# A change to a kernel

A Trainium2 kernel in raw Bass. Each change is traced through the code before it is run; then its result is given, and at the end why.

## The inputs

The reference program's inputs, by name, type and shape:

~~~text
L0_attn_x: float32 [8, 512, 256]
L0_attn_qw: float32 [256, 256]
L0_attn_qb: float32 [256]
L0_attn_kw: float32 [256, 256]
L0_attn_vw: float32 [256, 256]
L0_attn_vb: float32 [256]
L0_attn_ow: float32 [256, 256]
L0_attn_ob: float32 [256]
L0_attn_lna_w: float32 [256]
L0_attn_lnb_w: float32 [256]
L0_attn_lnc_w: float32 [16]
L0_attn_lnd_w: float32 [16]
L0_attn_lqw: float32 [16, 16]
L0_attn_lqb: float32 [16]
L0_attn_lkw: float32 [16, 16]
L0_attn_lkb: float32 [16]
L0_attn_lvw: float32 [16, 16]
L0_attn_lvb: float32 [16]
L0_ffn_router_weight: float32 [32, 256]
L0_ffn_router_bias: float32 [32]
L0_ffn_gate_w: float32 [32, 128, 256]
L0_ffn_up_w: float32 [32, 128, 256]
L0_ffn_down_w: float32 [32, 256, 128]
L0_ffn_shared_gate_w: float32 [256, 256]
L0_ffn_shared_up_w: float32 [256, 256]
L0_ffn_shared_down_w: float32 [256, 256]
~~~

## The kernel

This version passes the check below. Parts that the changes do not touch are left out, as marked.

~~~python
from contextlib import ExitStack
import numpy as np
import concourse.bass as bass
from concourse import mybir
F32 = mybir.dt.float32
BF16 = mybir.dt.bfloat16
I32 = mybir.dt.int32
U16 = mybir.dt.uint16
U32 = mybir.dt.uint32
ALU = mybir.AluOpType
ACT = mybir.ActivationFunctionType
AX = mybir.AxisListType
P = 128
BATCH, CTX, D = 8, 512, 256
HEADS, HD = 16, 16
ROWS = 16
TOKENS = BATCH * CTX
TT = TOKENS // P
REST = (CTX - ROWS) // ROWS
E, I, TOPK = 32, 128, 4
GROUPS, GSIZE, TOPG = 4, 8, 2
PAIRS = TOKENS * TOPK
KC = D // P
EPS = 1e-5
MASKED = -1e30
ITERATIONS = 3
DIFF_LIMIT, DIFF_FACTOR = 0.01, 0.1
ROUTE_SCALE = 2.5
SLOT_TILES = 160
assert (PAIRS + E * (P - 1)) // P <= SLOT_TILES
GROUPS_OF_TILES = [(1, 9), (9, 17), (17, 25), (25, 32)]
CODE = 0x800
HOTS = 8
N_CONSTS = 27
STEPS = 14
WEIGHT_PARTS = 2 * TOPK + 2
EXPERTS_AT = [0, 1, 2, 3, 4, 7, 8, 9, 10, 11]
SHARED_AT = [5, 12]
FED_AT = sorted(EXPERTS_AT + SHARED_AT)
DONE_AT = sorted(EXPERTS_AT + [s + 1 for s in SHARED_AT])
NEXP, NFED = len(EXPERTS_AT), len(FED_AT)
BODIES = SLOT_TILES // NEXP
RING = 5
LAG = 2
EIDS = 12
assert BODIES * len(SHARED_AT) == TT and NEXP % RING == 0
ATT_STEPS = 4 + 6 * ITERATIONS - 1 + 3
LOGIT_STEPS = [4 + 6 * it + 2 for it in range(ITERATIONS)]
TILES_AT = [0, 0, 4, 4, 8, 3, 3, 3, 3, 3] + [0] * (ATT_STEPS - 10)
ROUTED_AT = 9
assert sum(TILES_AT) == TT - 1 and TILES_AT[ROUTED_AT]
ROOTS = [1, 1, GROUPS_OF_TILES[0], GROUPS_OF_TILES[1], HEADS, GROUPS_OF_TILES[2], GROUPS_OF_TILES[3],
         *[HEADS] * ITERATIONS, 1]
ROW_PARTS = [("lna", D), ("lnb", D), ("ob", D), ("lqb", HD), ("lkb", HD), ("lvb", HD), ("lnc", HD),
             ("lnd", HD), ("bias", E)]
ROW_AT = {}
for _name, _n in ROW_PARTS:
    ROW_AT[_name] = (sum(n for _, n in ROW_PARTS[:len(ROW_AT)]), _n)
ROW_LEN = sum(n for _, n in ROW_PARTS)
def counted(table, step):
    body, s = divmod(step, STEPS)
    return body * len(table) + sum(x < s for x in table)
def wait_count(eng, sem, body, per_body, offset):
    if isinstance(body, int):
        if body * per_body + offset > 0:
            eng.wait_ge(sem, body * per_body + offset)
    else:
        assert per_body + offset > 0
        eng.wait_ge(sem, body * per_body + offset)
def build_program(nc, x, qkvo, gate_up, down, sh_gate_up, sh_down, router, rows, cols, local, out,
                  tokens_dram, pairs_dram):
    ctx = ExitStack()
    with ctx:
        def sb(name, shape, dt=F32):
            return ctx.enter_context(nc.sbuf_tensor(name, shape, dt))
        def sem(name):
            return ctx.enter_context(nc.semaphore(name))
        bank = [ctx.enter_context(nc.psum_tensor(f"bank{i}", [P, 512], F32)) for i in range(8)]
        gu_w = sb("gu_w", [P, E, KC, 2 * I])
# ... lines 80 to 82 left out
        x_sb = sb("x_sb", [P, TT, D])
# ... lines 84 to 96 left out
        pair_at = sb("pair_at", [P, SLOT_TILES], I32)
        tok_at = sb("tok_at", [P, SLOT_TILES + RING], I32)
        eids = sb("eids", [1, BODIES, EIDS], I32)
        def row(name):
            a, n = ROW_AT[name]
            return row_sb[:, a:a + n]
        scratch = sb("scratch", [P, 4 * TOPK * D])
        def piece(k, n=1):
            return scratch[:, k * TT * E:(k + n) * TT * E]
        sc3 = piece(0).rearrange("p (t e) -> p t e", e=E)
        sel = piece(1)
        hot_b = piece(2, 2).bitcast(BF16).rearrange("p (k t e) -> p k t e", k=TOPK, e=E)
        load4 = scratch[:, :].rearrange("p (s k d) -> p s k d", s=4, k=TOPK)
        work = sb("work", [P, 3, TT * E])
        small = sb("small", [P, 7, TT * GROUPS])
        idxf = sb("idxf", [P, TT, TOPK])
        e_row = sb("e_row", [P, 8, E])
        code_u = sb("code_u", [P, TT * TOPK], U16)
        lower = sb("lower", [P, P], BF16)
# ... lines 116 to 122 left out
        def lb(k, n=1):
            return loopb[:, k * D:(k + n) * D]
# ... lines 125 to 139 left out
        stage_g = sb("stage_g", [P, NEXP], I32)
        stage_s = sb("stage_s", [P, NEXP], I32)
# ... lines 142 to 154 left out
        at_T = lb(10).rearrange("p (c t) -> p c t", c=KC)
        att_out = lb(11, 3).rearrange("p (i n) -> p i n", i=3)
        prob = lb(14, 2)
        probT = lb(16, 2).rearrange("p (j t) -> p j t", j=4)
        keys = att_mem[:, 8 * D:16 * D].rearrange("p (c h t) -> p c h t", c=KC, t=P)
        vals = lb(18, 4).rearrange("p (g n) -> p g n", g=4)
        hst = sb("hst", [P, 6, HEADS])
# ... lines 162 to 164 left out
        att_x_in = sem("att_x_in")
        x_in = [sem(f"x_in{g}") for g in range(len(GROUPS_OF_TILES))]
        small_in = sem("small_in")
        attw_in = sem("attw_in")
        expert_w_in = sem("expert_w_in")
        consts_made = sem("consts_made")
        var_ready = sem("var_ready")
        rstd_ready = sem("rstd_ready")
        norm_ready = sem("norm_ready")
        xn_ready = sem("xn_ready")
        xn_turned = sem("xn_turned")
        xnT_ready = sem("xnT_ready")
        logits_done = sem("logits_done")
        tok_stored = [sem(f"tok_stored{s}") for s in range(4)]
        att_dve = sem("att_dve")
        att_pe = sem("att_pe")
        att_exp = sem("att_exp")
        dve_seq = sem("dve_seq")
        pool_seq = sem("pool_seq")
        scores_done = sem("scores_done")
        hot_ready = sem("hot_ready")
# ... lines 186 to 193 left out
        gathered = [sem(f"gathered{k}") for k in range(RING)]
        scattered = [sem(f"scattered{k}") for k in range(RING)]
        shared_in = [sem(f"shared_in{k}") for k in range(2)]
        staged = sem("staged")
# ... lines 198 to 200 left out
        silu_done = sem("silu_done")
        hid_ready = sem("hid_ready")
        hid_turned = sem("hid_turned")
        hidT_ready = sem("hidT_ready")
        y_done = sem("y_done")
        y_ready = sem("y_ready")
        pairs_in = [sem(f"pairs_in{s}") for s in range(4)]
        added = sem("added")
        tile_summed = sem("tile_summed")
        stored = sem("stored")
        turn_ps = [bank[0][:, 0:D].rearrange("p (c t) -> p c t", c=KC),
                   bank[1][:, 0:D].rearrange("p (c t) -> p c t", c=KC)]
        logit_ps = [bank[2], bank[3]]
        att_ps = bank[4:8]
# ... lines 215 to 217 left out
        pair_tiles = pairs_dram.rearrange("(p t k) d -> p t (k d)", t=TT, k=TOPK)
# ... lines 219 to 221 left out
        def _(sp):
            sp.dma_start(x_sb[:, 0, :], x[:, 0:ROWS, :]).then_inc(att_x_in, 16)
            sp.dma_start(row_sb[:, :], rows.to_broadcast([P, ROW_LEN])).then_inc(small_in, 16)
            sp.dma_start(rt_w[:, :, :], router).then_inc(small_in, 16)
            for g, (a, b) in enumerate(GROUPS_OF_TILES):
                sp.dma_start(x_sb[:, a:b, :].rearrange("p j d -> p (j d)"),
                             x_rest[:, :, (a - 1) * D:(b - 1) * D]).then_inc(x_in[g], 16)
            for n, t in enumerate(tile_order):
                if n == TT - 1:
                    for m in range(4):
                        e = slice(8 * m, 8 * m + 8)
                        sp.dma_start(gu_w[:, e], gate_up[:, e]).then_inc(expert_w_in, 16)
                    sp.dma_start(sgu_w[:, :, :, :], sh_gate_up).then_inc(expert_w_in, 16)
                    sp.dma_start(sdn_w[:, :, :], sh_down).then_inc(expert_w_in, 16)
                sp.wait_ge(xn_ready, n + 1)
                sp.dma_start(tok_tiles[:, t, :], xn[:, n % 4, :]).then_inc(tok_stored[n % 4], 16)
            sp.wait_ge(hot_ready, 2)
            for m in range(4):
                e = slice(8 * m, 8 * m + 8)
                sp.dma_start(dn_w[:, e], down[:, e]).then_inc(expert_w_in, 16)
            for s in range(4):
                sp.wait_ge(tok_stored[s], 16 * (TT // 4))
            sp.wait_ge(tables_ready, 1)
            for w in range(2):
                sp.dma_start(xs[:, w, :], tok_tiles[:, w, :]).then_inc(shared_in[w], 16)
            with sp.Fori(1, BODIES) as body:
                for w in range(2):
                    sp.wait_ge(x_turned, (body - 1) * NFED + counted(FED_AT, SHARED_AT[w]) + 1)
                    sp.dma_start(xs[:, w, :], tok_tiles[:, bass.ds(body * 2 + w, 1), :].rearrange("p a d -> p (a d)")
                                 ).then_inc(shared_in[w], 16)
            for k in range(RING):
                sp.wait_ge(scattered[k], 16 * (SLOT_TILES // RING))
            for t in range(TT):
                if t >= 4:
                    sp.wait_ge(tile_summed, t - 3)
                sp.dma_start(load4[:, t % 4].rearrange("p k d -> p (k d)"), pair_tiles[:, t, :]
                             ).then_inc(pairs_in[t % 4], 16)
        @block.gpsimd
        def _(pool):
            made = [0]
            def const(ins):
                made[0] += 1
                ins.then_inc(consts_made, 1)
                pool.wait_ge(consts_made, made[0])
# ... lines 266 to 269 left out
            rstds = [0]
            def inverse_root(what):
                rstds[0] += 1
                pool.wait_ge(var_ready, rstds[0])
                if what == HEADS:
                    pool.tensor_tensor(hst[:, 3, :], hst[:, 2, :], half[:, 0:HEADS], ALU.pow).then_inc(rstd_ready, 1)
                else:
                    a, b = (0, 1) if what == 1 else what
                    pool.tensor_tensor(rstd[:, a:b], var_e[:, a:b], half[:, a:b], ALU.pow).then_inc(rstd_ready, 1)
            inverse_root(ROOTS[0])
            inverse_root(ROOTS[1])
            const(pool.memset(ones_f[:, :], 1.0))
            const(pool.memset(ones_b[:, :], 1.0))
            for mask, n, width in ((head_mask, HEADS // 2, HD), (quad_mask, 4, 32)):
                const(pool.memset(mask[:, :], 1.0))
                const(pool.affine_select(mask[:, :], mask[:, :], [[-width, n]], ALU.is_ge, 0.0, base=0,
                                         channel_multiplier=1))
# ... lines 287 to 303 left out
            const(pool.iota(code_u[:, :], [[1, TT * TOPK]], base=CODE, channel_multiplier=TT * TOPK,
                            allow_small_or_imprecise_dtypes=True))
            const(pool.affine_select(lower[:, :], ones_b[:, :], [[1, P]], ALU.is_gt, 0.0, base=0,
                                     channel_multiplier=-1))
            const(pool.memset(tok_at[:, SLOT_TILES:], 0))
            assert made[0] == N_CONSTS
            for what in ROOTS[2:]:
                inverse_root(what)
            for s in range(4):
                pool.wait_ge(tok_stored[s], 16 * (TT // 4))
            pool.wait_ge(tables_ready, 1)
            def gather(k, index):
                pool.indirect_dma_start(out=xg[:, k, :], out_offset=None, in_=tokens_dram,
                                        in_offset=bass.IndirectOffsetOnAxis(ap=index, axis=0)
                                        ).then_inc(gathered[k], 16)
            for k in range(RING):
                gather(k, tok_at[:, k:k + 1])
            def wait_before_dma(sem_, body, per_body, offset):
                wait_count(pool, sem_, body, per_body, offset)
                if not isinstance(body, int):
                    pool.sem_inc(pool_seq, 1)
            def stage(body, h):
                for k in range(RING):
                    wait_count(pool, gathered[k], body, 16 * 2, 16 * h if not isinstance(body, int) or body else 0)
                    wait_count(pool, scattered[k], body, 16 * 2, 16 * (h - 1))
                if not isinstance(body, int):
                    pool.sem_inc(pool_seq, 1)
                at, first = h * RING, body * NEXP + h * RING
                pool.tensor_copy(stage_g[:, at:at + RING], tok_at[:, bass.ds(first + RING, RING)]).then_inc(staged, 1)
                pool.tensor_copy(stage_s[:, at:at + RING], pair_at[:, bass.ds(first, RING)]).then_inc(staged, 1)
            def scatter(body, u):
                back, column = divmod(u, NEXP)
                wait_before_dma(y_ready, body, NFED, counted(DONE_AT, back * STEPS + EXPERTS_AT[column]) + 1)
                pool.indirect_dma_start(out=pairs_dram,
                                        out_offset=bass.IndirectOffsetOnAxis(ap=stage_s[:, column:column + 1], axis=0),
                                        in_=yb[:, column % RING, :], in_offset=None, bounds_check=PAIRS - 1,
                                        oob_is_err=False).then_inc(scattered[column % RING], 16)
            def body_of(body, first, last):
                for u, step in enumerate(EXPERTS_AT):
                    k = u % RING
                    if u == 4 and not (isinstance(body, int) and body == 0):
                        stage(body, 1)
                    if u == 9 and not last:
                        stage(body + 1, 0)
                    if k == 0:
                        wait_before_dma(staged, body, 4, 2 + 2 * (u // RING))
                    if not (last and u >= NEXP - RING):
                        wait_before_dma(x_turned, body, NFED, counted(FED_AT, step) + 1)
                        gather(k, stage_g[:, u:u + 1])
                    if not (first and u < LAG):
                        scatter(body, u - LAG)
            stage(0, 0)
            stage(0, 1)
            body_of(0, True, False)
            with pool.Fori(1, BODIES - 1) as body:
                body_of(body, False, False)
            body_of(BODIES - 1, False, True)
            for u in range(NEXP - LAG, NEXP):
                scatter(BODIES - 1, u)
        @block.scalar
        def _(act):
            act.dma_start(w4[:, :, :, :], qkvo).then_inc(attw_in, 16)
            act.dma_start(col_sb[:, :], cols).then_inc(attw_in, 16)
            act.dma_start(local_sb[:, :, :], local).then_inc(attw_in, 16)
            def normalise(n, t):
                if n >= 4:
                    act.wait_ge(tok_stored[n % 4], 16 * (n // 4))
                    act.wait_ge(xn_turned, n - 3)
                act.activation(xn[:, n % 4, :], x_sb[:, t, :], ACT.Identity, bias=shift[:, t:t + 1],
                               scale=rstd[:, t:t + 1]).then_inc(xn_ready, 1)
            def keep_turned(n):
                act.wait_ge(xn_turned, n + 1)
                if n >= 2:
                    act.wait_ge(logits_done, n - 1)
                act.activation(xnT[:, n % 2], turn_ps[n % 2], ACT.Copy).then_inc(xnT_ready, 1)
            def scores(a, b):
                for h in range(2):
                    lo, hi = max(a, 16 * h), min(b, 16 * h + 16)
                    if lo < hi:
                        act.activation(sc3[:, lo:hi, :], logit_ps[h][:, (lo - 16 * h) * E:(hi - 16 * h) * E]
                                       .rearrange("p (t e) -> p t e", e=E), ACT.Sigmoid).then_inc(scores_done, 1)
            n = exps = 0
            for step, tiles in enumerate(TILES_AT):
                for _ in range(tiles):
                    t = tile_order[n]
                    for g, (a, b) in enumerate(GROUPS_OF_TILES):
                        if t == a:
                            act.wait_ge(norm_ready, g + 1)
                    normalise(n, t)
                    if n:
                        keep_turned(n - 1)
                    n += 1
                if step == ROUTED_AT:
                    keep_turned(n - 1)
                    act.wait_ge(logits_done, TT - 1)
                    scores(1, TT)
                if step in LOGIT_STEPS:
                    act.wait_ge(att_exp, 2 * exps + 1)
                    act.activation(prob, prob, ACT.Exp, scale=float(HD) ** -0.5).then_inc(att_exp, 1)
                    exps += 1
            act.wait_ge(norm_ready, len(GROUPS_OF_TILES) + 1)
            normalise(n, 0)
            keep_turned(n)
            act.wait_ge(logits_done, TT)
            scores(0, 1)
            def keep_x(body, step):
                f = counted(FED_AT, step)
                wait_count(act, x_turned, body, NFED, f + 1)
                prev = FED_AT[(f - 2) % NFED] + (1 if FED_AT[(f - 2) % NFED] in SHARED_AT else 0)
                wait_count(act, gu_done, body, STEPS, (f - 2) // NFED * STEPS + prev + 1)
                act.activation(xT[:, f % 2], turn_ps[f % 2], ACT.Copy).then_inc(xT_ready, 1)
            def gate(body, step):
                wait_count(act, gu_done, body, STEPS, step + 1)
                wait_count(act, hid_ready, body, STEPS, step - 1)
                act.activation(silu[:, step % 2], bank[2 + step % 2][:, 0:I], ACT.Silu).then_inc(silu_done, 1)
            def body_of(body, last):
                for step in range(STEPS):
                    gate(body, step)
                    if (step + 2) % STEPS in FED_AT and not (last and step + 2 >= STEPS):
                        keep_x(body, step + 2)
            act.wait_ge(tables_ready, 1)
            keep_x(0, 0)
            keep_x(0, 1)
            body_of(0, False)
            with act.Fori(1, BODIES - 1) as body:
                body_of(body, False)
            body_of(BODIES - 1, True)
            for g, (a, b) in enumerate([(0, 1), *GROUPS_OF_TILES]):
                act.wait_ge(tile_summed, b)
                if g == 0:
                    act.dma_start(out[:, 0:ROWS, :], x_sb[:, 0, :]).then_inc(stored, 16)
                else:
                    act.dma_start(out_rest[:, :, (a - 1) * D:(b - 1) * D],
                                  x_sb[:, a:b, :].rearrange("p j d -> p (j d)")).then_inc(stored, 16)
            act.wait_ge(stored, 16 * (1 + len(GROUPS_OF_TILES)))
        @block.tensor
        def _(pe):
            pe.wait_ge(consts_made, 3)
            pe.wait_ge(small_in, 32)
            def turn(n):
                pe.wait_ge(xn_ready, n + 1)
                if n >= 2:
                    pe.wait_ge(xnT_ready, n - 1)
                for c in range(KC):
                    ins = pe.transpose(turn_ps[n % 2][:, c, :], xn[:, n % 4, c * P:(c + 1) * P], ident[:, :])
                ins.then_inc(xn_turned, 1)
            def logits(n, t):
                pe.wait_ge(xnT_ready, n + 1)
                o = logit_ps[t // 16][:, (t % 16) * E:(t % 16 + 1) * E]
                for c in range(KC):
                    ins = pe.matmul(o, xnT[:, n % 2, c, :], rt_w[:, c, :], start=(c == 0), stop=(c == KC - 1),
                                    skip_group_check=True)
                ins.then_inc(logits_done, 1)
            step, turned = [0], [0]
            def after_dve():
                for _ in range(TILES_AT[step[0]]):
                    n = turned[0]
                    turn(n)
                    if n:
                        logits(n - 1, tile_order[n - 1])
                    turned[0] += 1
                if step[0] == ROUTED_AT:
                    logits(TT - 2, tile_order[TT - 2])
                step[0] += 1
                pe.wait_ge(att_dve, step[0])
            after_dve()
            pe.wait_ge(attw_in, 48)
            for m, src in enumerate((at_a, at_b)):
                for c in range(KC):
                    ins = pe.transpose(att_ps[0][:, (m * KC + c) * P:(m * KC + c + 1) * P],
                                       src[:, c * P:(c + 1) * P], ident[:, :])
            ins.then_inc(att_pe, 1)
            after_dve()
            for m, src in ((0, 0), (1, 1), (2, 1)):
                for c in range(KC):
                    for k in range(KC):
                        ins = pe.matmul(att_ps[1 + m][:, c * P:(c + 1) * P], w4[:, m, k, c * P:(c + 1) * P],
                                        inT[:, src, k, :], start=(k == 0), stop=(k == KC - 1))
            ins.then_inc(att_pe, 1)
            after_dve()
            for m, src in ((0, at_T), (1, at_d.rearrange("p (c t) -> p c t", c=KC))):
                for c in range(KC):
                    ins = pe.matmul(att_ps[m][:, c * P:(c + 1) * P], src[:, c, :],
                                    blockw[:, 1 + m].rearrange("p h d -> p (h d)"), start=True, stop=True)
            ins.then_inc(att_pe, 1)
            after_dve()
            for c in range(KC):
                ins = pe.transpose(att_ps[2][:, c * P:(c + 1) * P], at_a[:, c * P:(c + 1) * P], ident[:, :])
            for g in range(4):
                ins = pe.matmul(att_ps[(0, 3)[g // 2]][:, (g % 2) * D:(g % 2 + 1) * D],
                                spread[:, g].rearrange("p a t -> p (a t)"), at_b, start=True, stop=True)
            ins.then_inc(att_pe, 1)
            for it in range(ITERATIONS):
                after_dve()
                for c in range(KC):
                    ins = pe.matmul(att_ps[0][:, c * P:(c + 1) * P], q_cur[:, c, :],
                                    blockw[:, 0].rearrange("p h d -> p (h d)"), start=True, stop=True)
                ins.then_inc(att_pe, 1)
                after_dve()
                for c in range(KC):
                    ins = pe.transpose(att_ps[1][:, c * P:(c + 1) * P], at_a[:, c * P:(c + 1) * P], ident[:, :])
                ins.then_inc(att_pe, 1)
                after_dve()
                for g in range(4):
                    for c in range(KC):
                        ins = pe.matmul(att_ps[2][32 * g:32 * g + 32, c * D:(c + 1) * D],
                                        at_T[:, c, 32 * g:32 * g + 32],
                                        keys[:, c, :, 32 * g:32 * g + 32], start=True, stop=True)
                ins.then_inc(att_pe, 1)
                after_dve()
                for j in range(4):
                    ins = pe.transpose(att_ps[3][:, j * P:(j + 1) * P], prob[:, j * P:(j + 1) * P], ident[:, :])
                ins.then_inc(att_pe, 1)
                after_dve()
                for g in range(4):
                    for j in range(4):
                        ins = pe.matmul(att_ps[0][32 * g:32 * g + 32, 64 * j:64 * j + 64],
                                        probT[:, j, 32 * g:32 * g + 32], vals[:, g, 64 * j:64 * j + 64],
                                        start=True, stop=True)
                ins.then_inc(att_pe, 1)
                if it < ITERATIONS - 1:
                    after_dve()
                    for c in range(KC):
                        ins = pe.transpose(att_ps[1][:, c * P:(c + 1) * P],
                                           att_out[:, it, c * P:(c + 1) * P], ident[:, :])
                    ins.then_inc(att_pe, 1)
            after_dve()
            pe.matmul(att_ps[2][:, 0:1], ones_f[:, :], dsum[:, 0:1], start=True, stop=True).then_inc(att_pe, 1)
# ... lines 532 to 552 left out
            def codes(i, first=False, last=False):
                for b in range(2):
                    pe.wait_ge(pairs_hot, i * 2 + b + 1)
                    for h in range(HOTS):
                        ins = pe.matmul(bank[0][:, 0:SLOT_TILES], hotr[:, b, :, h], hotj[:, b, :, h],
                                        start=(first and b == h == 0), stop=(last and b == 1 and h == HOTS - 1))
                    ins.then_inc(pairs_used, 1)
# ... lines 560 to 598 left out
            def turn_hid(body, step):
                wait_count(pe, hid_ready, body, STEPS, step + 1)
                wait_count(pe, hidT_ready, body, STEPS, step - 1)
                pe.transpose(bank[4 + step % 2][:, 0:P], hid[:, step % 2], ident[:, :]).then_inc(hid_turned, 1)
            def down_of(body, step, eid):
# ... lines 604 to 614 left out
                ins.then_inc(y_done, 1)
            def body_of(body, first, last):
                src = (eids[0:1, body, 0:NEXP] if isinstance(body, int)
                       else eids[0:1, bass.ds(body, 1), 0:NEXP].rearrange("p a n -> p (a n)"))
                _, ids = nc.values_load_multi_w_load_instructions(
                    src, engines=(mybir.EngineType.PE,), min_val=0, max_val=E - 1,
                    skip_runtime_bounds_check_because="clamped to E - 1 where the table is made")
                eid_of = {s: ids[u] for u, s in enumerate(EXPERTS_AT)}
                for step in range(STEPS):
                    gate_up_of(body, step, eid_of.get(step))
                    if (step + 2) % STEPS in FED_AT and not (last and step + 2 >= STEPS):
                        turn_x(body, step + 2)
                    if not (first and step < 1):
                        turn_hid(body, step - 1)
                    if not (first and step < 2):
                        down_of(body, step - 2, eid_of.get(step - 2))
# ... lines 631 to 640 left out
        def _(dve):
            done = [0]
            def seq(ins):
                done[0] += 1
                ins.then_inc(dve_seq, 1)
                dve.wait_ge(dve_seq, done[0])
            roots = [0]
            def root():
                roots[0] += 1
                dve.wait_ge(rstd_ready, roots[0])
            def ask_root(a, b):
                dve.tensor_scalar(var_e[:, a:b], mv[:, a:b, 1:2].rearrange("p t a -> p (t a)"), EPS, None, ALU.add
                                  ).then_inc(var_ready, 1)
            def shifts(a, b):
                root()
                dve.scalar_tensor_tensor(shift[:, a:b], mv[:, a:b, 0:1].rearrange("p t a -> p (t a)"), -1.0,
                                         rstd[:, a:b], ALU.mult, ALU.mult).then_inc(norm_ready, 1)
            def statistics(g):
                a, b = GROUPS_OF_TILES[g]
                dve.wait_ge(x_in[g], 16)
                seq(dve.tensor_tensor(x_sb[:, a:b, :], x_sb[:, a:b, :],
                                      row("ob").unsqueeze(1).to_broadcast([P, b - a, D]), ALU.add))
                for t in range(a, b):
                    ins = dve.bn_stats(stats[:, t, :], x_sb[:, t, :])
                seq(ins)
                for t in range(a, b):
                    ins = dve.bn_aggr(mv[:, t, :], stats[:, t, :])
                seq(ins)
                ask_root(a, b)
            def route(a, b):
                n = b - a
                TG = n * GROUPS
                dve.wait_ge(scores_done, 3 if a == 0 else 2)
                sel_ab = sel[:, a * E:b * E]
                sel3 = sel_ab.rearrange("p (t e) -> p t e", e=E)
# ... lines 676 to 693 left out
                def groups(k):
                    return small[:, k, 0:TG].rearrange("p (t g) -> p t g", g=GROUPS)
# ... lines 696 to 730 left out
            others = route(1, TT)
            def fill(parts):
                for _ in range(parts):
                    next(others, None)
            pes, exps = [0], [0]
            def to_pe(ins):
                ins.then_inc(att_dve, 1)
            def from_pe():
                pes[0] += 1
                dve.wait_ge(att_pe, pes[0])
            dve.wait_ge(att_x_in, 16)
            dve.wait_ge(small_in, 32)
            x0 = x_sb[:, 0, :]
            def centred(dst, src):
                seq(dve.bn_stats(stats[:, 0, :], src))
                seq(dve.bn_aggr(mv[:, 0, :], stats[:, 0, :]))
                ask_root(0, 1)
                root()
                seq(dve.tensor_scalar(dst, src, mv[:, 0, 0:1], rstd[:, 0:1], ALU.subtract, ALU.mult))
            centred(at_c, x0)
            centred(at_d, at_c)
            dve.wait_ge(consts_made, N_CONSTS)
            dve.wait_ge(attw_in, 48)
            centre = hst[:, 5, 0:4]
            biases = row_sb[:, ROW_AT["lqb"][0]:ROW_AT["lqb"][0] + 2 * HD].rearrange("p (m d) -> p m d", m=2)
            for k, what in enumerate((local_sb[:, 0:2, :], biases)):
                mean = centre[:, 2 * k:2 * k + 2]
                seq(dve.tensor_reduce(mean, what, AX.X, ALU.add))
# ... lines 759 to 766 left out
            to_pe(dve.tensor_tensor(at_b, at_d, row("lnb"), ALU.mult))
            statistics(0)
            from_pe()
            to_pe(dve.tensor_copy(inT[:, :, :, :].rearrange("p m c t -> p (m c t)"), att_ps[0][:, :]))
            shifts(*GROUPS_OF_TILES[0])
            statistics(1)
            shifts(*GROUPS_OF_TILES[1])
            from_pe()
            for c in range(KC):
                dve.tensor_scalar(q_cur[:, c, :], att_ps[1][:, c * P:(c + 1) * P], col_sb[:, c:c + 1], None, ALU.add)
                dve.tensor_copy(at_T[:, c, :], att_ps[2][:, c * P:(c + 1) * P])
                ins = dve.tensor_scalar(at_d[:, c * P:(c + 1) * P], att_ps[3][:, c * P:(c + 1) * P],
                                        col_sb[:, 2 + c:3 + c], None, ALU.add)
            to_pe(ins)
            from_pe()
            def heads(ap):
                return ap.rearrange("p (h d) -> p h d", d=HD)
            def per_head(ap):
                return ap.unsqueeze(2).to_broadcast([P, HEADS, HD])
            def per_dim(ap):
                return ap.unsqueeze(1).to_broadcast([P, HEADS, HD])
            def head_norm(dst, ps, bias, weight, fill_wait):
                seq(dve.tensor_tensor(heads(at_c), heads(ps), per_dim(row(bias)), ALU.add))
                seq(dve.tensor_tensor(at_d, at_c, at_c, ALU.mult))
                seq(dve.tensor_reduce(hst[:, 0, :], heads(at_d), AX.X, ALU.add))
                dve.tensor_scalar(hst[:, 2, :], hst[:, 0, :], 1.0 / HD, EPS, ALU.mult, ALU.add).then_inc(var_ready, 1)
                fill_wait()
                root()
                seq(dve.tensor_tensor(heads(at_c), heads(at_c), per_head(hst[:, 3, :]), ALU.mult))
                return dve.tensor_tensor(heads(dst), heads(at_c), per_dim(row(weight)), ALU.mult)
# ... lines 797 to 811 left out
            prob3 = prob.rearrange("p (h k) -> p h k", k=32)
            def per_row(ap):
                return ap.unsqueeze(2).to_broadcast([P, HEADS, 32])
            for it in range(ITERATIONS):
                from_pe()
                to_pe(head_norm(at_a, att_ps[0][:, 0:D], "lqb", "lnc", lambda: fill(3 if it else 0)))
                from_pe()
                to_pe(dve.tensor_copy(at_T[:, :, :].rearrange("p c t -> p (c t)"), att_ps[1][:, 0:D]))
                fill(3 if it else 0)
                from_pe()
                seq(dve.tensor_tensor(prob3, att_ps[2][:, :].rearrange("p (h k) -> p h k", k=32),
                                      batch_mask[:, :, :].rearrange("p a k -> p (a k)").unsqueeze(1).to_broadcast([P, HEADS, 32]),
                                      ALU.add))
                seq(dve.tensor_reduce(hst[:, 0, :], prob3, AX.X, ALU.max))
                exps[0] += 2
                dve.tensor_tensor(prob3, prob3, per_row(hst[:, 0, :]), ALU.subtract).then_inc(att_exp, 1)
                dve.wait_ge(att_exp, exps[0])
                to_pe(dve.tensor_reduce(hst[:, 1, :], prob3, AX.X, ALU.add))
                fill(2 if it else 0)
                from_pe()
                to_pe(dve.tensor_copy(probT[:, :, :].rearrange("p j t -> p (j t)"), att_ps[3][:, :]))
                seq(dve.reciprocal(hst[:, 4, :], hst[:, 1, :]))
                fill(2 if it else 0)
                from_pe()
                o = att_out[:, it, :]
                ins = dve.tensor_tensor(heads(o), heads(att_ps[0][:, 0:D]), per_head(hst[:, 4, :]), ALU.mult)
                if it < ITERATIONS - 1:
                    to_pe(ins)
                    from_pe()
                    to_pe(dve.tensor_tensor(q_cur[:, :, :].rearrange("p c t -> p (c t)"),
                                            q_cur[:, :, :].rearrange("p c t -> p (c t)"), att_ps[1][:, 0:D], ALU.add))
                else:
                    seq(ins)
            for _ in others:
                pass
            seq(dve.tensor_tensor(at_b, att_out[:, 1, :], att_out[:, 0, :], ALU.subtract))
            to_pe(dve.tensor_reduce(dsum[:, 0:1], at_b, AX.X, ALU.add, apply_absolute_value=True))
            from_pe()
# ... lines 850 to 858 left out
            seq(dve.tensor_tensor(at_a, x0, row("ob"), ALU.add))
# ... lines 860 to 908 left out
            def hot_pairs(i, first=False):
                for b in range(2):
                    if not first:
                        dve.wait_ge(pairs_used, i * 2 + b - 1)
                    g = (slice(b * HOTS, b * HOTS + HOTS) if first else bass.ds(i * (2 * HOTS) + b * HOTS, HOTS))
                    def by(column, n):
                        return column.unsqueeze(1).to_broadcast([P, n, HOTS])
                    dve.tensor_tensor(hotr[:, b], iota_b[:, 0:P, :], by(slot_b[:, 0, g], P), ALU.is_equal
                                      ).then_inc(rows_hot, 1)
                    dve.tensor_tensor(hotj[:, b], iota_b[:, :, :], by(slot_b[:, 1, g], SLOT_TILES), ALU.is_equal)
                    dve.wait_ge(rows_hot, i * 2 + b + 1)
                    dve.tensor_tensor(hotr[:, b], hotr[:, b], by(codes_b[:, g], P), ALU.mult).then_inc(pairs_hot, 1)
# ... lines 921 to 949 left out
            def hidden(body, step):
                wait_count(dve, silu_done, body, STEPS, step + 1)
                wait_count(dve, hid_turned, body, STEPS, step - 1)
                dve.tensor_tensor(hid[:, step % 2], silu[:, step % 2], bank[2 + step % 2][:, I:2 * I], ALU.mult
                                  ).then_inc(hid_ready, 1)
            def keep_hid(body, step):
                wait_count(dve, hid_turned, body, STEPS, step + 1)
                wait_count(dve, y_done, body, STEPS, step - 1)
                dve.tensor_copy(hidT[:, step % 2], bank[4 + step % 2][:, 0:P]).then_inc(hidT_ready, 1)
            def keep_y(body, step):
# ... lines 960 to 972 left out
                else:
                    u = EXPERTS_AT.index(s) + NEXP * (step // STEPS)
                    wait_count(dve, scattered[u % RING], body, 16 * NEXP // RING, 16 * (u // RING))
                    dve.tensor_copy(yb[:, u % RING, :], ps).then_inc(y_ready, 1)
            def body_of(body, first):
                for step in range(STEPS):
                    hidden(body, step)
                    if not (first and step < 1):
                        keep_hid(body, step - 1)
                    if not (first and step < 2):
                        keep_y(body, step - 2)
                    if first and 1 <= step <= WEIGHT_PARTS:
                        weights(step - 1)
# ... lines 986 to 989 left out
            keep_y(BODIES - 1, STEPS - 2)
            keep_y(BODIES - 1, STEPS - 1)
            for t in range(0, TT, 2):
                for k in range(TOPK):
                    for tile in (t, t + 1):
                        if k == 0:
                            dve.wait_ge(pairs_in[tile % 4], 16 * (tile // 4 + 1))
                        else:
                            dve.wait_ge(added, t * (TOPK - 1) + (k - 1) * 2 + tile - t + 1)
                        ins = dve.scalar_tensor_tensor(x_sb[:, tile, :], load4[:, tile % 4, k, :],
                                                       wts[:, tile, k:k + 1], x_sb[:, tile, :], ALU.mult, ALU.add)
                        ins.then_inc(added if k < TOPK - 1 else tile_summed, 1)
def kernel(**inputs):
    import concourse.bacc as bacc
    from concourse.bass_utils import run_bass_kernel_spmd
    a = {n.replace("L0_attn_", "").replace("L0_ffn_", ""): np.asarray(v) for n, v in inputs.items()}
    def chunked(w):
        w = w.reshape(*w.shape[:-2], -1, P, w.shape[-1])
        return np.ascontiguousarray(np.moveaxis(w, -2, 0))
    gate_up = np.concatenate([a["gate_w"], a["up_w"]], axis=1).transpose(0, 2, 1)
    shared = np.concatenate([a["shared_gate_w"].reshape(2, I, D), a["shared_up_w"].reshape(2, I, D)],
                            axis=1).transpose(0, 2, 1)
    wide = {"lna": "lna_w", "lnb": "lnb_w", "lnc": "lnc_w", "lnd": "lnd_w", "bias": "router_bias"}
    arrays = {
        "in_x": np.ascontiguousarray(a["x"]),
        "in_qkvo": chunked(np.stack([a[n].T for n in ("qw", "kw", "vw", "ow")])),
        "in_gate_up": chunked(gate_up),
        "in_down": np.ascontiguousarray(a["down_w"].transpose(2, 0, 1)),
        "in_sh_gate_up": chunked(shared),
        "in_sh_down": chunked(a["shared_down_w"].T),
        "in_router": chunked(a["router_weight"].T),
        "in_rows": np.concatenate([a[wide.get(n, n)] for n, _ in ROW_PARTS])[None],
        "in_cols": np.ascontiguousarray(np.concatenate([a["qb"].reshape(KC, P), a["vb"].reshape(KC, P)]).T),
        "in_local": np.ascontiguousarray(
            np.stack([np.tile(a[n].T, (P // HD, 1)) for n in ("lqw", "lkw", "lvw")], axis=1)),
    }
    nc = bacc.Bacc("TRN2", target_bir_lowering=False, num_devices=1)
    args = [nc.dram_tensor(n, v.shape, mybir.dt.from_np(v.dtype), kind="ExternalInput").ap()
            for n, v in arrays.items()]
    out = nc.dram_tensor("out", (BATCH, CTX, D), F32, kind="ExternalOutput").ap()
    tokens_dram = nc.dram_tensor("tokens_dram", (TOKENS, D), F32).ap()
    pairs_dram = nc.dram_tensor("pairs_dram", (PAIRS, D), F32).ap()
    build_program(nc, *args, out, tokens_dram, pairs_dram)
    r = run_bass_kernel_spmd(nc, [arrays], core_ids=[0])
    return r.results[0]["out"]
~~~

## The check

Each version is built for the chip and then run in the instruction-level simulator with its race detector on. The run must end, and the outputs must be finite and agree with the reference within bounds. A version can fail by a data race, a semaphore race, a deadlock, NaN or inf, wrong values, a read of memory that it has not written, or a refusal by the build. The simulator fills memory that was never written with NaN and refuses most reads of bytes that still belong to an earlier tile.

## Change 1, to the kernel above

~~~diff
--- before.py
+++ after.py
@@ -29,6 +29,9 @@
 SLOT_TILES = 160
 assert (PAIRS + E * (P - 1)) // P <= SLOT_TILES
 GROUPS_OF_TILES = [(1, 9), (9, 17), (17, 25), (25, 32)]
+POOL_GROUP = 2
+OUT_GROUPS = [(0, 1), (1, 9), (9, 17), (17, 25), (25, 29), (29, 32)]
+LOADS = 8
 CODE = 0x800
 HOTS = 8
 N_CONSTS = 27
@@ -41,13 +44,13 @@
 NEXP, NFED = len(EXPERTS_AT), len(FED_AT)
 BODIES = SLOT_TILES // NEXP
 RING = 5
-LAG = 2
+LAG = 3
 EIDS = 12
 assert BODIES * len(SHARED_AT) == TT and NEXP % RING == 0
 ATT_STEPS = 4 + 6 * ITERATIONS - 1 + 3
 LOGIT_STEPS = [4 + 6 * it + 2 for it in range(ITERATIONS)]
-TILES_AT = [0, 0, 4, 4, 8, 3, 3, 3, 3, 3] + [0] * (ATT_STEPS - 10)
-ROUTED_AT = 9
+TILES_AT = [0, 0, 8, 8, 8, 1, 2, 2, 2] + [0] * (ATT_STEPS - 9)
+ROUTED_AT = 8
 assert sum(TILES_AT) == TT - 1 and TILES_AT[ROUTED_AT]
 ROOTS = [1, 1, GROUPS_OF_TILES[0], GROUPS_OF_TILES[1], HEADS, GROUPS_OF_TILES[2], GROUPS_OF_TILES[3],
          *[HEADS] * ITERATIONS, 1]
@@ -106,7 +109,8 @@
         sc3 = piece(0).rearrange("p (t e) -> p t e", e=E)
         sel = piece(1)
         hot_b = piece(2, 2).bitcast(BF16).rearrange("p (k t e) -> p k t e", k=TOPK, e=E)
-        load4 = scratch[:, :].rearrange("p (s k d) -> p s k d", s=4, k=TOPK)
+        load4 = gu_w[:, 0:2 * LOADS].rearrange("p (s e) c i -> p s (e c i)", s=LOADS
+                                               ).rearrange("p s (k d) -> p s k d", k=TOPK)
         work = sb("work", [P, 3, TT * E])
         small = sb("small", [P, 7, TT * GROUPS])
         idxf = sb("idxf", [P, TT, TOPK])
@@ -168,6 +172,7 @@
         attw_in = sem("attw_in")
         expert_w_in = sem("expert_w_in")
         consts_made = sem("consts_made")
+        bias_added = sem("bias_added")
         var_ready = sem("var_ready")
         rstd_ready = sem("rstd_ready")
         norm_ready = sem("norm_ready")
@@ -176,7 +181,7 @@
         xnT_ready = sem("xnT_ready")
         logits_done = sem("logits_done")
         tok_stored = [sem(f"tok_stored{s}") for s in range(4)]
-        att_dve = sem("att_dve")
+        att_ready = sem("att_ready")
         att_pe = sem("att_pe")
         att_exp = sem("att_exp")
         dve_seq = sem("dve_seq")
@@ -204,7 +209,7 @@
         hidT_ready = sem("hidT_ready")
         y_done = sem("y_done")
         y_ready = sem("y_ready")
-        pairs_in = [sem(f"pairs_in{s}") for s in range(4)]
+        pairs_in = [sem(f"pairs_in{s}") for s in range(LOADS)]
         added = sem("added")
         tile_summed = sem("tile_summed")
         stored = sem("stored")
@@ -252,10 +257,10 @@
             for k in range(RING):
                 sp.wait_ge(scattered[k], 16 * (SLOT_TILES // RING))
             for t in range(TT):
-                if t >= 4:
-                    sp.wait_ge(tile_summed, t - 3)
-                sp.dma_start(load4[:, t % 4].rearrange("p k d -> p (k d)"), pair_tiles[:, t, :]
-                             ).then_inc(pairs_in[t % 4], 16)
+                if t >= LOADS:
+                    sp.wait_ge(tile_summed, t - LOADS + 1)
+                sp.dma_start(load4[:, t % LOADS].rearrange("p k d -> p (k d)"), pair_tiles[:, t, :]
+                             ).then_inc(pairs_in[t % LOADS], 16)
         @block.gpsimd
         def _(pool):
             made = [0]
@@ -276,8 +281,6 @@
                 else:
                     a, b = (0, 1) if what == 1 else what
                     pool.tensor_tensor(rstd[:, a:b], var_e[:, a:b], half[:, a:b], ALU.pow).then_inc(rstd_ready, 1)
-            inverse_root(ROOTS[0])
-            inverse_root(ROOTS[1])
             const(pool.memset(ones_f[:, :], 1.0))
             const(pool.memset(ones_b[:, :], 1.0))
             for mask, n, width in ((head_mask, HEADS // 2, HD), (quad_mask, 4, 32)):
@@ -307,8 +310,15 @@
                                      channel_multiplier=-1))
             const(pool.memset(tok_at[:, SLOT_TILES:], 0))
             assert made[0] == N_CONSTS
-            for what in ROOTS[2:]:
+            for what in ROOTS:
                 inverse_root(what)
+                if what == GROUPS_OF_TILES[0]:
+                    a, b = GROUPS_OF_TILES[POOL_GROUP]
+                    pool.wait_ge(small_in, 32)
+                    pool.wait_ge(x_in[POOL_GROUP], 16)
+                    pool.tensor_tensor(x_sb[:, a:b, :], x_sb[:, a:b, :],
+                                       row("ob").unsqueeze(1).to_broadcast([P, b - a, D]),
+                                       ALU.add).then_inc(bias_added, 1)
             for s in range(4):
                 pool.wait_ge(tok_stored[s], 16 * (TT // 4))
             pool.wait_ge(tables_ready, 1)
@@ -322,15 +332,6 @@
                 wait_count(pool, sem_, body, per_body, offset)
                 if not isinstance(body, int):
                     pool.sem_inc(pool_seq, 1)
-            def stage(body, h):
-                for k in range(RING):
-                    wait_count(pool, gathered[k], body, 16 * 2, 16 * h if not isinstance(body, int) or body else 0)
-                    wait_count(pool, scattered[k], body, 16 * 2, 16 * (h - 1))
-                if not isinstance(body, int):
-                    pool.sem_inc(pool_seq, 1)
-                at, first = h * RING, body * NEXP + h * RING
-                pool.tensor_copy(stage_g[:, at:at + RING], tok_at[:, bass.ds(first + RING, RING)]).then_inc(staged, 1)
-                pool.tensor_copy(stage_s[:, at:at + RING], pair_at[:, bass.ds(first, RING)]).then_inc(staged, 1)
             def scatter(body, u):
                 back, column = divmod(u, NEXP)
                 wait_before_dma(y_ready, body, NFED, counted(DONE_AT, back * STEPS + EXPERTS_AT[column]) + 1)
@@ -341,10 +342,6 @@
             def body_of(body, first, last):
                 for u, step in enumerate(EXPERTS_AT):
                     k = u % RING
-                    if u == 4 and not (isinstance(body, int) and body == 0):
-                        stage(body, 1)
-                    if u == 9 and not last:
-                        stage(body + 1, 0)
                     if k == 0:
                         wait_before_dma(staged, body, 4, 2 + 2 * (u // RING))
                     if not (last and u >= NEXP - RING):
@@ -352,8 +349,6 @@
                         gather(k, stage_g[:, u:u + 1])
                     if not (first and u < LAG):
                         scatter(body, u - LAG)
-            stage(0, 0)
-            stage(0, 1)
             body_of(0, True, False)
             with pool.Fori(1, BODIES - 1) as body:
                 body_of(body, False, False)
@@ -401,6 +396,14 @@
                     act.wait_ge(att_exp, 2 * exps + 1)
                     act.activation(prob, prob, ACT.Exp, scale=float(HD) ** -0.5).then_inc(att_exp, 1)
                     exps += 1
+                if step + 1 in LOGIT_STEPS:
+                    act.wait_ge(att_pe, step + 1)
+                    act.activation(at_T[:, :, :].rearrange("p c t -> p (c t)"), att_ps[1][:, 0:D], ACT.Copy
+                                   ).then_inc(att_ready, 1)
+                if step - 1 in LOGIT_STEPS:
+                    act.wait_ge(att_pe, step + 1)
+                    act.activation(probT[:, :, :].rearrange("p j t -> p (j t)"), att_ps[3][:, :], ACT.Copy
+                                   ).then_inc(att_ready, 1)
             act.wait_ge(norm_ready, len(GROUPS_OF_TILES) + 1)
             normalise(n, 0)
             keep_turned(n)
@@ -416,26 +419,39 @@
                 wait_count(act, gu_done, body, STEPS, step + 1)
                 wait_count(act, hid_ready, body, STEPS, step - 1)
                 act.activation(silu[:, step % 2], bank[2 + step % 2][:, 0:I], ACT.Silu).then_inc(silu_done, 1)
+            def stage(body, h):
+                for k in range(RING):
+                    wait_count(act, gathered[k], body, 16 * 2, 16 * h if not isinstance(body, int) or body else 0)
+                    wait_count(act, scattered[k], body, 16 * 2, 16 * (h - 1))
+                at, first = h * RING, body * NEXP + h * RING
+                act.activation(stage_g[:, at:at + RING], tok_at[:, bass.ds(first + RING, RING)], ACT.Copy).then_inc(staged, 1)
+                act.activation(stage_s[:, at:at + RING], pair_at[:, bass.ds(first, RING)], ACT.Copy).then_inc(staged, 1)
             def body_of(body, last):
                 for step in range(STEPS):
                     gate(body, step)
                     if (step + 2) % STEPS in FED_AT and not (last and step + 2 >= STEPS):
                         keep_x(body, step + 2)
+                    if step + 2 == EXPERTS_AT[NEXP // 2 - 1] and not (isinstance(body, int) and body == 0):
+                        stage(body, 1)
+                    if step + 2 == EXPERTS_AT[NEXP - 1] and not last:
+                        stage(body + 1, 0)
             act.wait_ge(tables_ready, 1)
+            stage(0, 0)
+            stage(0, 1)
             keep_x(0, 0)
             keep_x(0, 1)
             body_of(0, False)
             with act.Fori(1, BODIES - 1) as body:
                 body_of(body, False)
             body_of(BODIES - 1, True)
-            for g, (a, b) in enumerate([(0, 1), *GROUPS_OF_TILES]):
+            for g, (a, b) in enumerate(OUT_GROUPS):
                 act.wait_ge(tile_summed, b)
                 if g == 0:
                     act.dma_start(out[:, 0:ROWS, :], x_sb[:, 0, :]).then_inc(stored, 16)
                 else:
                     act.dma_start(out_rest[:, :, (a - 1) * D:(b - 1) * D],
                                   x_sb[:, a:b, :].rearrange("p j d -> p (j d)")).then_inc(stored, 16)
-            act.wait_ge(stored, 16 * (1 + len(GROUPS_OF_TILES)))
+            act.wait_ge(stored, 16 * len(OUT_GROUPS))
         @block.tensor
         def _(pe):
             pe.wait_ge(consts_made, 3)
@@ -465,7 +481,7 @@
                 if step[0] == ROUTED_AT:
                     logits(TT - 2, tile_order[TT - 2])
                 step[0] += 1
-                pe.wait_ge(att_dve, step[0])
+                pe.wait_ge(att_ready, step[0])
             after_dve()
             pe.wait_ge(attw_in, 48)
             for m, src in enumerate((at_a, at_b)):
@@ -658,8 +674,11 @@
             def statistics(g):
                 a, b = GROUPS_OF_TILES[g]
                 dve.wait_ge(x_in[g], 16)
-                seq(dve.tensor_tensor(x_sb[:, a:b, :], x_sb[:, a:b, :],
-                                      row("ob").unsqueeze(1).to_broadcast([P, b - a, D]), ALU.add))
+                if g == POOL_GROUP:
+                    dve.wait_ge(bias_added, 1)
+                else:
+                    seq(dve.tensor_tensor(x_sb[:, a:b, :], x_sb[:, a:b, :],
+                                          row("ob").unsqueeze(1).to_broadcast([P, b - a, D]), ALU.add))
                 for t in range(a, b):
                     ins = dve.bn_stats(stats[:, t, :], x_sb[:, t, :])
                 seq(ins)
@@ -734,12 +753,13 @@
                     next(others, None)
             pes, exps = [0], [0]
             def to_pe(ins):
-                ins.then_inc(att_dve, 1)
+                ins.then_inc(att_ready, 1)
             def from_pe():
                 pes[0] += 1
                 dve.wait_ge(att_pe, pes[0])
+            def by_scalar():
+                pes[0] += 1
             dve.wait_ge(att_x_in, 16)
-            dve.wait_ge(small_in, 32)
             x0 = x_sb[:, 0, :]
             def centred(dst, src):
                 seq(dve.bn_stats(stats[:, 0, :], src))
@@ -749,6 +769,7 @@
                 seq(dve.tensor_scalar(dst, src, mv[:, 0, 0:1], rstd[:, 0:1], ALU.subtract, ALU.mult))
             centred(at_c, x0)
             centred(at_d, at_c)
+            dve.wait_ge(small_in, 32)
             dve.wait_ge(consts_made, N_CONSTS)
             dve.wait_ge(attw_in, 48)
             centre = hst[:, 5, 0:4]
@@ -770,7 +791,6 @@
             to_pe(dve.tensor_copy(inT[:, :, :, :].rearrange("p m c t -> p (m c t)"), att_ps[0][:, :]))
             shifts(*GROUPS_OF_TILES[0])
             statistics(1)
-            shifts(*GROUPS_OF_TILES[1])
             from_pe()
             for c in range(KC):
                 dve.tensor_scalar(q_cur[:, c, :], att_ps[1][:, c * P:(c + 1) * P], col_sb[:, c:c + 1], None, ALU.add)
@@ -778,6 +798,7 @@
                 ins = dve.tensor_scalar(at_d[:, c * P:(c + 1) * P], att_ps[3][:, c * P:(c + 1) * P],
                                         col_sb[:, 2 + c:3 + c], None, ALU.add)
             to_pe(ins)
+            shifts(*GROUPS_OF_TILES[1])
             from_pe()
             def heads(ap):
                 return ap.rearrange("p (h d) -> p h d", d=HD)
@@ -815,8 +836,7 @@
             for it in range(ITERATIONS):
                 from_pe()
                 to_pe(head_norm(at_a, att_ps[0][:, 0:D], "lqb", "lnc", lambda: fill(3 if it else 0)))
-                from_pe()
-                to_pe(dve.tensor_copy(at_T[:, :, :].rearrange("p c t -> p (c t)"), att_ps[1][:, 0:D]))
+                by_scalar()
                 fill(3 if it else 0)
                 from_pe()
                 seq(dve.tensor_tensor(prob3, att_ps[2][:, :].rearrange("p (h k) -> p h k", k=32),
@@ -827,19 +847,19 @@
                 dve.tensor_tensor(prob3, prob3, per_row(hst[:, 0, :]), ALU.subtract).then_inc(att_exp, 1)
                 dve.wait_ge(att_exp, exps[0])
                 to_pe(dve.tensor_reduce(hst[:, 1, :], prob3, AX.X, ALU.add))
+                by_scalar()
                 fill(2 if it else 0)
                 from_pe()
-                to_pe(dve.tensor_copy(probT[:, :, :].rearrange("p j t -> p (j t)"), att_ps[3][:, :]))
                 seq(dve.reciprocal(hst[:, 4, :], hst[:, 1, :]))
-                fill(2 if it else 0)
-                from_pe()
                 o = att_out[:, it, :]
                 ins = dve.tensor_tensor(heads(o), heads(att_ps[0][:, 0:D]), per_head(hst[:, 4, :]), ALU.mult)
                 if it < ITERATIONS - 1:
                     to_pe(ins)
+                    fill(1 if it else 2)
                     from_pe()
                     to_pe(dve.tensor_tensor(q_cur[:, :, :].rearrange("p c t -> p (c t)"),
                                             q_cur[:, :, :].rearrange("p c t -> p (c t)"), att_ps[1][:, 0:D], ALU.add))
+                    fill(1 if it else 2)
                 else:
                     seq(ins)
             for _ in others:
@@ -993,10 +1013,10 @@
                 for k in range(TOPK):
                     for tile in (t, t + 1):
                         if k == 0:
-                            dve.wait_ge(pairs_in[tile % 4], 16 * (tile // 4 + 1))
+                            dve.wait_ge(pairs_in[tile % LOADS], 16 * (tile // LOADS + 1))
                         else:
                             dve.wait_ge(added, t * (TOPK - 1) + (k - 1) * 2 + tile - t + 1)
-                        ins = dve.scalar_tensor_tensor(x_sb[:, tile, :], load4[:, tile % 4, k, :],
+                        ins = dve.scalar_tensor_tensor(x_sb[:, tile, :], load4[:, tile % LOADS, k, :],
                                                        wts[:, tile, k:k + 1], x_sb[:, tile, :], ALU.mult, ALU.add)
                         ins.then_inc(added if k < TOPK - 1 else tile_summed, 1)
 def kernel(**inputs):
~~~

### Trace

**Step 1: hunks.**
- Constants: `POOL_GROUP`, `OUT_GROUPS`, `LOADS = 8`; `LAG` 2 to 3; `TILES_AT` and `ROUTED_AT` moved earlier.
- `load4` leaves `scratch` and becomes a view of `gu_w[:, 0:16]`.
- Semaphores: `bias_added` is new, `att_dve` becomes `att_ready`, `pairs_in` has 8.
- SP: the pair loads use 8 slots.
- Pool: all roots come after the consts; group 2's bias add goes to Pool; `stage` is removed.
- Scalar: `at_T` and `probT` copies that increment `att_ready`; `stage` added; output by `OUT_GROUPS`.
- PE waits on `att_ready`.
- Vector: `bias_added` wait, `by_scalar`, later `small_in` wait, later `shifts(1)`, moved `fill` calls, 8-slot sums.

**Step 2: `load4`.** `gu_w` has 32 experts of 2*256 = 512 fp32 each. Sixteen experts are 8192 elements; with s=8, e=2, each slot is 1024 = 4*256, so the shape fits. Could a load overwrite weights that PE still reads? SP first waits `scattered[k] >= 16*32` for all five k. The last expert scatter follows `y_ready`, `y_done` and PE's step 11 of body 15. The tail step 12 is the shared expert, whose weights are loaded into `sgu_w` and `sdn_w`. `gate_up_of` is left out; by the tables, no expert step follows 11. Closed by the scattered waits.

**Step 3: slots of the pair loads.** t=0..7 load freely. t=8 waits `tile_summed >= 1`, tile 0, the slot's last user. t=31 waits 24, so tile 23 is finished. The k=3 instruction increments `tile_summed`, and tiles rise in order. Vector waits `16*(tile//8+1)`: 16 for tile 7, 32 for 8, 64 for 31. Each semaphore has one load in flight. `added` is untouched. The output ranges cover 0..31 in six DMAs, and the final wait is 96. All agree.

**Step 4: is `att_ready`, with two incrementing engines, a semaphore race?** PE's `after_dve` number i waits i+1. For iteration 0: `att_pe` 5 leads to Vector's head_norm, increment 6; `att_pe` 6 to Scalar at step 5 (5+1 in LOGIT_STEPS), increment 7; `att_pe` 7 to the subtract, exp and reduce, increment 8; `att_pe` 8 to Scalar at step 7, increment 9; `att_pe` 9 to `att_out`, 10; `att_pe` 10 to `q_cur`, 11. Each increment needs the preceding `att_pe`, which needs the preceding increment, so the engines cannot swap. Iteration 2: Scalar's step 17 waits 18 and step 19 waits 20, the same places. Vector's `pes` goes 5, (6), 7, (8), 9, 10, so the counts match.

**Step 5: data of the moved copies.** Scalar reads `att_ps[1]` after PE's transposes and writes `at_T`, which PE last read before `att_pe` 3, or 7 for the next iteration. `probT` was last read before `att_pe` 9. During these copies Vector runs only `fill` or waits, and PE can touch only banks 0..3 for tiles until `att_ready` rises. No shared PSUM bank results. `hst[:, 1]` is read by the reciprocal after `att_pe` 9, which follows increment 8, so its producer is complete. `route` is partly left out; its first part waits `scores_done`, and the first `fill` with work now follows `att_pe` 9.

**Step 6: can the new tile schedule deadlock?** The counts sum to 8+8+8+1+2+2+2 = 31. Step 2 takes group 0; `shifts(0)` follows increment 2 with no wait for `att_pe` 2. Step 3 takes group 1; `shifts(1)` follows increment 3, and PE emits `att_pe` 3 before asking for those tiles. Step 4 takes group 2, step 5 the first tile of group 3. Their shifts are in left-out lines. `ROOTS` puts both groups' roots before the first iteration's HEADS root, and the printed loop contains no `shifts`, so root order puts them before the loop's wait for `att_pe` 5. PE has emitted `att_pe` 4 by then. At step 6 PE wants tile n=25 after `att_pe` 6; Scalar needs just that value to finish its copy and proceed. At step 8 `logits(30)` needs `keep_turned(30)`, which Scalar does before `scores`; both precede `att_pe` 9. The first `fill` therefore finds its scores coming. No cycle.

**Step 7: Pool start and bias.** The consts wait only on their own counter in the printed lines; 287 to 303 are partly unseen. `centred` needs only `x0`, immediates and the root, so the later `small_in` wait is enough: the first printed `row_sb` use comes after it. Pool's add waits `small_in` 32 and `x_in[2]` 16; Vector's group 2 statistics wait `bias_added` 1. The operands are SBUF only, legal for Pool, which the Trainium skill bars only from PSUM (PSUM page). The condition matches `(1, 9)` once, so the bias is added once.

**Step 8: `stage` on Scalar, counts.** `stage(0,0)` and `stage(0,1)` have no positive thresholds and follow `tables_ready`. They give `staged` 4; Pool waits 2 and 4. At body b, `stage(b,1)` runs at Scalar step 2, `stage(b+1,0)` at step 9; totals are 4b+4 and 4b+6. Body 14 stages (15,0); body 15 stages (15,1) only. The last index range ends at 150+5+5+5 = 165, the width of `tok_at`.

**Step 9: does LAG 3 with these waits hang?** `stage(b,1)` needs `scattered >= 32b`, including the previous body's u=9, now issued at Pool's u=2. Pool there needs `x_turned` of step 2, which PE turns at step 0, and `y_ready` of step 11, made at the previous step 13. Neither needs Scalar beyond step 2. `stage(b+1,0)` at step 9 needs the scatter of u=4, issued at Pool u=7, after the turn for step 9, done at PE step 7. Its `staged` 4b+4 was supplied at Scalar step 2. Vector's `yb` reuse for u=5 waits for scatter 0, at Pool u=3. The y_ready offset for u=-3..-1 stays positive with body at least 1. The tail scatters 7, 8, 9. No cycle.

**Step 10: overwriting staged indices.** Columns 0..4 are rewritten after `gathered >= 32(b+1)` and `scattered >= 32b+16`, exactly their last uses; columns 5..9 after 32b+16 and 32b. Can a later DMA on the semaphore fill the count early? A later gather waits `x_turned`, after PE consumed the former; a later scatter waits `y_ready`, behind Vector's wait on that slot. Only one is in flight per semaphore.

**Step 11: operands of the staging copies.** ScalarE computes in FP32 (the Trainium skill's ScalarE page); token indices below 4096 and pair indices below 16384 stay exact. The pad value's maker is unseen. A register wait directly before an engine instruction with a `bass.ds` operand already occurs in `hot_pairs`, and no printed line waits for `pool_seq`, so the missing `sem_inc` removes no data dependency. The Trainium skill does not say whether int32 Copy is restricted in SBUF.

**Step 12: weighing.** No fault was found. The riskiest new access is Scalar's rewrite of `stage_s` and `stage_g`, closed by the `wait_count` pairs on `gathered` and `scattered`; next is `load4` over `gu_w`, closed by the five `scattered` waits. The remaining doubt lies in unseen lines and int32 activation. The forecast is a pass.

Verdict before the run: it passes the check (chance of passing: 85 in 100).

### Result

The version passed the check.

## Why change 1 passed

A near version failed with a data race:

~~~text
RaceCondition: Single-core race (core 0)
READ(hst) without proper synchronization with prior op WRITE(hst) which is DVE instruction #126, but this READ is only synchronized with DVE instructions through #125.
Prior Instruction I-3150 : DVE TensorReduce wait:S[att_exp]>=2 out=[dt.float32@hst_set+16:[[96, 128], [1, 16]]] in=[dt.float32@loopb_set+3584:[[5632, 128], [32, 16], [1, 32]]] op=AluOpType.add axis=AxisListType.X  update:S[att_ready]++1
Current Instruction I-3151 : DVE Reciprocal out=[dt.float32@hst_set+64:[[96, 128], [1, 16]]] in=[dt.float32@hst_set+16:[[96, 128], [1, 16]]]  update:S[dve_seq]++1
~~~

From that version to this one:

~~~diff
--- before.py
+++ after.py
@@ -849,7 +849,7 @@
                 to_pe(dve.tensor_reduce(hst[:, 1, :], prob3, AX.X, ALU.add))
                 by_scalar()
-                seq(dve.reciprocal(hst[:, 4, :], hst[:, 1, :]))
                 fill(2 if it else 0)
                 from_pe()
+                seq(dve.reciprocal(hst[:, 4, :], hst[:, 1, :]))
                 o = att_out[:, it, :]
                 ins = dve.tensor_tensor(heads(o), heads(att_ps[0][:, 0:D]), per_head(hst[:, 4, :]), ALU.mult)
~~~

The fragile place is the Vector queue after `dve.tensor_reduce(hst[:, 1, :], ...)`. Its completion increments only `att_ready`. `by_scalar()` merely advances a Python count, because Scalar now makes the `probT` copy, so the old Vector wait for `att_pe` 8 is gone.

In the passing version `from_pe()` stands before `dve.reciprocal(hst[:, 4, :], hst[:, 1, :])`. In iteration 0 it waits for `att_pe` 9. PE reaches 9 only after waiting for `att_ready` 9, past the reduce's increment 8, so the reduce is complete.

The near version placed the reciprocal directly after `by_scalar()`, before `from_pe()`. Its message names the pair: I-3151 reads the `hst` that I-3150, Vector instruction #126, writes, and the read is synchronized only through #125. In the kernel before the change, the `from_pe()` for `att_pe` 8, ahead of the `probT` copy, gave this protection.

The deciding rule is in the message and in the Trainium skill's VectorE page: queue order and the DRAIN do not make a same-engine read-after-write safe; a semaphore does. The page measured stale scalar operands and stale tile tails, not this tensor-input pair, so harm from it on a chip is likely but not run.

The trace in hindsight. The forecast was right. Step 5 decided it: "`hst[:, 1]` is read by the reciprocal after `att_pe` 9, which follows increment 8"; step 4 supplies the chain, which a recount confirms from `att_pe` 5 and increment 6 to `att_pe` 10 and increment 11. Step 12 ranks the staged indices and `load4` as riskiest and leaves out `hst`, the access that the near version broke. Steps 2, 5, 6, 7 and 11 leaned partly on left-out lines, and step 11 also on an analogy with `hot_pairs`. The pass settles, for build and simulator, the doubts over int32 Copy on Scalar and the missing `sem_inc`; on a chip both remain not run.

To carry over. When a copy moves from Vector to another engine and its `from_pe()` goes with it, check each later Vector read of an earlier Vector result for another wait, or an explicit drain, that shows the producer complete.
